# A change to a kernel

A Trainium2 kernel in Tile for eight cores. Each change is traced through the code before it is run; then its result is given, and at the end why.

## The inputs

From the reference program:

~~~python
kernel_name = 'mk_xattn_ffn_d1_seqx_r4_0c28ee'
~~~

The reference program's inputs, by name, type and shape, before any split over the cores:

~~~text
x: bfloat16 [8, 256, 256]
ctx_1024: bfloat16 [8, 256, 256]
L0_xattn_Wq: bfloat16 [256, 256]
L0_xattn_bq: bfloat16 [256]
L0_xattn_Wk: bfloat16 [256, 256]
L0_xattn_bk: bfloat16 [256]
L0_xattn_Wv: bfloat16 [256, 256]
L0_xattn_bv: bfloat16 [256]
L0_xattn_Wo: bfloat16 [256, 256]
L0_xattn_bo: bfloat16 [256]
L0_ffn_Wr: bfloat16 [8, 256]
L0_ffn_W1: bfloat16 [8, 1024, 256]
L0_ffn_b1: bfloat16 [8, 1024]
L0_ffn_W2: bfloat16 [8, 256, 1024]
L0_ffn_b2: bfloat16 [8, 256]
~~~

## The kernel

This version passes the check below.

~~~python
from concourse import mybir
from concourse.masks import make_identity
BF = mybir.dt.bfloat16
F32 = mybir.dt.float32
I32 = mybir.dt.int32
U32 = mybir.dt.uint32
A = mybir.AluOpType
AF = mybir.ActivationFunctionType
AX = mybir.AxisListType
E = mybir.EngineType
SAFE2 = 16.0 * 60.0 * 60.0
ALL = ("core_a", "core_b", "hbm")
def input_shard_spec():
    return {"x": (ALL, None, None), "ctx_1024": (ALL, None, None)}
def kernel(tc, ins, outs):
    nc = tc.nc
    out = outs[0]
    x = ins["x"][0]
    ctx = ins["ctx_1024"][0]
    Wq, Wk, Wv, Wo = (ins[f"L0_xattn_W{c}"][:, :] for c in "qkvo")
    bq, bv, bo = (ins[f"L0_xattn_b{c}"] for c in "qvo")
    Wr = ins["L0_ffn_Wr"][:, :]
    W1, b1 = ins["L0_ffn_W1"], ins["L0_ffn_b1"]
    W2, b2 = ins["L0_ffn_W2"], ins["L0_ffn_b2"]
    V, S, G, T = nc.vector, nc.scalar, nc.gpsimd, nc.tensor
    with (
        tc.sbuf_pool(name="const", bufs=1) as cp,
        tc.sbuf_pool(name="work", bufs=2) as wp,
        tc.psum_pool(name="ps", bufs=1) as pp,
        tc.manual_schedule(engines={E.PE, E.Activation, E.DVE, E.Pool}),
    ):
        BUFS = {"t": 3, "m": 1, "o": 1, "h": 2, "y": 1}
        def ps(tag, shape, dt, name):
            return pp.tile(shape, dt, name=name, tag=tag, bufs=BUFS[tag])
        ctxT = cp.tile([128, 2, 256], BF, name="ctxT")
        WvT = cp.tile([128, 2, 256], BF, name="WvT")
        WoT = cp.tile([128, 2, 256], BF, name="WoT")
        W1T = [cp.tile([128, 2, 1024], BF, name=f"W1T{e}") for e in range(8)]
        W2T = [cp.tile([128, 8, 256], BF, name=f"W2T{e}") for e in range(8)]
        xin = [cp.tile([128, 256], BF, name=f"xin{t}") for t in range(2)]
        Wqn = cp.tile([128, 2, 256], BF, name="Wqn")
        Wkn = cp.tile([128, 2, 256], BF, name="Wkn")
        Wrn = cp.tile([8, 256], BF, name="Wrn")
        b1n = cp.tile([64, 128], BF, name="b1n")
        b2n = cp.tile([8, 256], BF, name="b2n")
        bvo = cp.tile([1, 2, 256], BF, name="bvo")
        bpad = cp.tile([1, 16, 32], BF, name="bpad")
        ident = cp.tile([128, 128], BF, name="ident")
        r2 = "(t p) c -> p t c"
        S.dma_start(xin[0][:], x[0:128, :])
        S.dma_start(Wkn[:], Wk.rearrange(r2, p=128))
        S.dma_start(Wqn[:], Wq.rearrange(r2, p=128))
        S.dma_start(xin[1][:], x[128:256, :])
        nc.sync.dma_start_transpose(ctxT[:], ctx)
        nc.sync.dma_start_transpose(WvT[:], Wv)
        nc.sync.dma_start_transpose(WoT[:], Wo)
        for e in range(8):
            nc.sync.dma_start_transpose(W1T[e][:], W1[e])
            nc.sync.dma_start_transpose(W2T[e][:], W2[e])
        wz = cp.tile([128, 256], BF, name="wz")
        V.memset(wz[:], 0.0)
        make_identity(nc, ident[:])
        V.memset(bpad[:, :, 16:32], 0.0)
        G.dma_start(bpad[:, :, 0:16], bq[:].rearrange("(o h d) -> o h d", o=1, d=16))
        iota_i = cp.tile([128, 8], I32, name="iota_i")
        G.iota(iota_i[:], pattern=[[1, 8]], base=0, channel_multiplier=0)
        G.dma_start(bvo[:, 0, :], bv[:].unsqueeze(0))
        G.dma_start(bvo[:, 1, :], bo[:].unsqueeze(0))
        G.dma_start(Wrn[:], Wr)
        G.dma_start(b1n[:], b1[:, :].rearrange("e (t m) -> (e t) m", m=128))
        mhalf = cp.tile([128, 1], F32, name="mhalf")
        V.memset(mhalf[:], -0.5)
        ones = cp.tile([1, 256], BF, name="ones")
        V.memset(ones[:], 1.0)
        WkP = cp.tile([128, 2, 16, 32], BF, name="WkP")
        V.memset(WkP[:, :, :, 16:32], 0.0)
        WqP = cp.tile([128, 2, 16, 32], BF, name="WqP")
        V.memset(WqP[:, :, :, 16:32], 0.0)
        Vaug = cp.tile([128, 2, 16, 17], BF, name="Vaug")
        V.memset(Vaug[:, :, :, 16:17], 1.0)
        colones = cp.tile([128, 1], BF, name="colones")
        V.memset(colones[:], 1.0)
        blk = cp.tile([128, 4], BF, name="blk")
        V.memset(blk[:], 0.0)
        for j in range(4):
            V.memset(blk[32 * j : 32 * j + 32, j : j + 1], 1.0)
        identF = cp.tile([128, 128], F32, name="identF")
        V.tensor_copy(identF[:], ident[:])
        iota8 = cp.tile([128, 8], F32, name="iota8")
        V.tensor_copy(iota8[:], iota_i[:])
        dz = wp.tile([128, 1], F32, name="dz")
        S.copy(dz[:], mhalf[:])
        wu = ps("y", [128, 256], F32, "wu")
        for i in range(18):
            T.matmul(wu[:], wz[:, 0:128], wz[:], start=True, stop=True)
        def pad_tr(nat, nm):
            p = ps("t", [128, 2, 2, 128], BF, "p" + nm)
            for c in range(2):
                for o in range(2):
                    T.transpose(p[:, c, o, :], nat[:, o, c * 128 : c * 128 + 128], ident[:])
            return p
        def pad_copy(p, dst):
            v = [p[:, c].rearrange("p o (h d) -> p (o h) d", d=16) for c in range(2)]
            V.tensor_copy(dst[:, 0, :, 0:16], v[0])
            S.copy(dst[:, 1, :, 0:16], v[1])
        def wslice(w, c, g):
            return w[:, c, 4 * g : 4 * g + 4, :].rearrange("p a b -> p (a b)")
        def q_mm(o, t, g, last=True):
            T.matmul(o, bpad[:, 4 * g : 4 * g + 4, :].rearrange("o a b -> o (a b)"), ones[:, 0:128], start=True, stop=False)
            for c in range(2):
                T.matmul(o, wslice(WqP, c, g), xnT[t][:, c, :], start=False, stop=(last and c == 1))
        def ln_stats(src, nm):
            st = wp.tile([128, 6], F32, name="st" + nm)
            mv = wp.tile([128, 2], F32, name="mv" + nm)
            ve = wp.tile([128, 1], F32, name="ve" + nm)
            rs = wp.tile([128, 1], F32, name="rs" + nm)
            V.bn_stats(st[:], src[:])
            V.bn_aggr(mv[:], st[:])
            V.tensor_scalar(ve[:], mv[:, 1:2], 1e-5, None, op0=A.add)
            G.tensor_tensor(rs[:], ve[:], mhalf[:], op=A.pow)
            return mv, rs
        def ln_apply(dst, src, mv, rs):
            V.tensor_scalar(dst[:], src[:], mv[:, 0:1], rs[:, 0:1], op0=A.subtract, op1=A.mult)
        KT = cp.tile([128, 4, 256], BF, name="KT")
        xnT = [cp.tile([128, 2, 128], BF, name=f"xnT{t}") for t in range(2)]
        QT = [cp.tile([128, 4, 128], BF, name=f"QT{t}") for t in range(2)]
        xn = [cp.tile([128, 256], BF, name=f"xn{t}") for t in range(2)]
        def k_mm(gp):
            kp = ps("h", [128, 2, 256], F32, "kp")
            for i in range(2):
                for c in range(2):
                    T.matmul(kp[:, i, :], wslice(WkP, c, 2 * gp + i), ctxT[:, c, :], start=(c == 0), stop=(c == 1))
            return kp
        def x_tr(t):
            xp = ps("t", [128, 2, 128], BF, "xp")
            for c in range(2):
                T.transpose(xp[:, c, :], xn[t][:, c * 128 : c * 128 + 128], ident[:])
            return xp
        a0 = ln_stats(xin[0], "a0")
        pk = pad_tr(Wkn, "wk")
        pad_copy(pk, WkP)
        pq = pad_tr(Wqn, "wq")
        ln_apply(xn[0], xin[0], *a0)
        xp0 = x_tr(0)
        S.copy(xnT[0][:], xp0[:])
        pad_copy(pq, WqP)
        k0 = k_mm(0)
        V.tensor_copy(KT[:, 0:2, :], k0[:])
        k1 = k_mm(1)
        qp0 = [ps("y", [128, 2, 128], F32, "qp0"), ps("m", [128, 2, 128], F32, "qp1")]
        for gp in range(2):
            for i in range(2):
                q_mm(qp0[gp][:, i, :], 0, 2 * gp + i)
            if gp == 0:
                S.copy(QT[0][:, 0:2, :], qp0[0][:])
        V.tensor_copy(QT[0][:, 2:4, :], qp0[1][:])
        S.copy(KT[:, 2:4, :], k1[:])
        PT = [cp.tile([128, 16, 2, 128], BF, name=f"PT{t}") for t in range(2)]
        Ops = [None, None]
        def st_mm(dst, n, q):
            g0, j = 2 * (n // 4), n % 4
            r = slice(32 * j, 32 * j + 32)
            for i in range(2):
                for k in range(2):
                    T.matmul(dst[:, i, k, :], KT[r, g0 + i, k * 128 : k * 128 + 128], q[r, i, :], start=True, stop=True)
        def st(t, n):
            g0 = 2 * (n // 4)
            tp = ps("t", [128, 2, 2, 128], F32, "tp")
            st_mm(tp, n, QT[t][:, g0 : g0 + 2, :])
            return tp
        def ex(t, n, tp):
            h0 = 8 * (n // 4) + n % 4
            return S.activation(PT[t][:, h0 : h0 + 5 : 4, :, :], tp[:], AF.Exp, scale=0.25)
        def pv(t, n):
            h0 = 8 * (n // 4) + n % 4
            for h in (h0, h0 + 4):
                for k in range(2):
                    T.matmul(Ops[t][:, h, 0:17], PT[t][:, h, k, :], Vaug[:, k, h, :], start=(k == 0), stop=(k == 1))
        def true_max_attention(t):
            negI = wp.tile([128, 128], BF, name="negI")
            V.tensor_scalar(negI[:], ident[:], -1.0, None, op0=A.mult)
            onerow = wp.tile([128, 128], BF, name="onerow")
            V.memset(onerow[:], 1.0)
            stg = wp.tile([128, 4, 128], BF, name="stg")
            V.memset(stg[:], 0.0)
            for gp in range(2):
                g0 = 2 * gp
                for j in range(4):
                    sp = ps("h", [128, 2, 256], F32, "sp")
                    r = slice(32 * j, 32 * j + 32)
                    for i in range(2):
                        T.matmul(sp[:, i, :], QT[t][r, g0 + i, :], KT[r, g0 + i, :], start=True, stop=True)
                    V.tensor_reduce(stg[:, g0 : g0 + 2, 32 * j], sp[:], axis=AX.X, op=A.max)
                mT = ps("y", [128, 2, 128], F32, "mT")
                for i in range(2):
                    T.matmul(mT[:, i, :], stg[:, g0 + i, :], negI[:], start=True, stop=True)
                ms = wp.tile([128, 2, 128], BF, name="ms")
                V.tensor_copy(ms[:], mT[:])
                for j in range(4):
                    tp = ps("m", [128, 2, 2, 128], F32, "tpm")
                    r = slice(32 * j, 32 * j + 32)
                    for i in range(2):
                        for k in range(2):
                            T.matmul(tp[:, i, k, :], KT[r, g0 + i, k * 128 : k * 128 + 128], QT[t][r, g0 + i, :], start=True, stop=False)
                            T.matmul(tp[:, i, k, :], onerow[r, :], ms[r, i, :], start=False, stop=True)
                    ex(t, 4 * gp + j, tp)
                    pv(t, 4 * gp + j)
        tps = {}
        for n in range(2):
            tps[0, n] = st(0, n)
            ex(0, n, tps[0, n])
        a1 = ln_stats(xin[1], "a1")
        for k in range(2):
            vp = ps("h", [128, 256], F32, "vp")
            for c in range(2):
                T.matmul(vp[:], ctxT[:, c, k * 128 : k * 128 + 128], WvT[:, c, :], start=(c == 0), stop=(c == 1))
            V.tensor_copy(Vaug[:, k, :, 0:16], vp[:].rearrange("p (h d) -> p h d", d=16))
        tps[0, 2] = st(0, 2)
        ex(0, 2, tps[0, 2])
        ln_apply(xn[1], xin[1], *a1)
        Ops[0] = ps("o", [128, 16, 32], F32, "Ops0")
        pv(0, 0)
        tps[0, 3] = st(0, 3)
        ex(0, 3, tps[0, 3])
        xp1 = ps("m", [128, 2, 128], BF, "xp1")
        for c in range(2):
            T.transpose(xp1[:, c, :], xn[1][:, c * 128 : c * 128 + 128], ident[:])
        V.tensor_copy(xnT[1][:], xp1[:])
        KS = wp.tile([128, 4, 256], BF, name="KS")
        V.tensor_tensor(KS[:], KT[:], KT[:], op=A.mult)
        pv(0, 1)
        tps[0, 4] = st(0, 4)
        ex(0, 4, tps[0, 4])
        qp1 = ps("y", [128, 4, 128], F32, "qpB")
        for g in range(4):
            q_mm(qp1[:, g, :], 1, g)
        V.tensor_copy(QT[1][:], qp1[:])
        QS = [wp.tile([128, 4, 128], BF, name=f"QS{t}") for t in range(2)]
        for t in range(2):
            V.tensor_tensor(QS[t][:], QT[t][:], QT[t][:], op=A.mult)
        pv(0, 2)
        tps[0, 5] = st(0, 5)
        ex(0, 5, tps[0, 5])
        nrm = ps("m", [128, 4, 4, 4], F32, "nrm")
        for g in range(4):
            for k in range(2):
                T.matmul(nrm[:, k, g, :], KS[:, g, k * 128 : k * 128 + 128], blk[:], start=True, stop=True)
        for t in range(2):
            for g in range(4):
                T.matmul(nrm[:, 2 + t, g, :], QS[t][:, g, :], blk[:], start=True, stop=True)
        nm = wp.tile([128, 2], F32, name="nm")
        V.tensor_reduce(nm[:], nrm[:].rearrange("p (a b) g j -> p a (b g j)", a=2), axis=AX.X, op=A.max)
        pv(0, 3)
        tps[0, 6] = st(0, 6)
        ex(0, 6, tps[0, 6])
        nt = ps("m", [1, 2, 128], F32, "nt")
        for i in range(2):
            T.matmul(nt[:, i, :], nm[:, i : i + 1], identF[:], start=True, stop=True)
        n2 = wp.tile([1, 2], F32, name="n2")
        V.tensor_reduce(n2[:], nt[:], axis=AX.X, op=A.max)
        bnd = wp.tile([1, 1], F32, name="bnd")
        V.tensor_tensor(bnd[:], n2[:, 0:1], n2[:, 1:2], op=A.mult)
        flag = wp.tile([1, 1], I32, name="flag")
        V.tensor_scalar(flag[:], bnd[:], SAFE2, None, op0=A.is_gt)
        pv(0, 4)
        tps[0, 7] = st(0, 7)
        ex(0, 7, tps[0, 7])
        boX = cp.tile([1, 256], BF, name="boX")
        WrT = cp.tile([128, 2, 8], F32, name="WrT")
        b1T = cp.tile([128, 64], F32, name="b1T")
        cps = ps("h", [128, 2], F32, "cps")
        for c in range(2):
            T.matmul(cps[:, c : c + 1], bvo[:, 0, c * 128 : c * 128 + 128], ones[:, 0:1], start=True, stop=True)
        colb = wp.tile([128, 2], BF, name="colb")
        V.tensor_copy(colb[:], cps[:])
        wrp = ps("h", [128, 2, 8], BF, "wrp")
        for c in range(2):
            T.transpose(wrp[:, c, :], Wrn[:, c * 128 : c * 128 + 128], ident[0:8, 0:8])
        V.tensor_copy(WrT[:], wrp[:])
        b1p = ps("m", [128, 64], BF, "b1p")
        T.transpose(b1p[:], b1n[:], ident[0:64, 0:64])
        V.tensor_copy(b1T[:], b1p[:])
        G.dma_start(b2n[:], b2[:, :])
        pv(0, 5)
        tps[1, 0] = st(1, 0)
        bop = ps("h", [1, 256], F32, "bop")
        T.matmul(bop[:], colb[:, 0:1], WoT[:, 0, :], start=True, stop=False)
        T.matmul(bop[:], colb[:, 1:2], WoT[:, 1, :], start=False, stop=False)
        T.matmul(bop[:], ones[:, 0:1], bvo[:, 1, :], start=False, stop=True)
        V.tensor_copy(boX[:], bop[:])
        pv(0, 6)
        tps[1, 1] = st(1, 1)
        pv(0, 7)
        tps[1, 2] = st(1, 2)
        unsafe = nc.values_load(flag[0:1, 0:1], min_val=0, max_val=1, engines=[E.PE, E.DVE, E.Activation])
        with tc.If(unsafe != 0):
            true_max_attention(0)
        x1 = [cp.tile([128, 256], F32, name=f"x1{t}") for t in range(2)]
        x2 = [cp.tile([128, 256], F32, name=f"x2{t}") for t in range(2)]
        x2T = [cp.tile([128, 2, 128], BF, name=f"x2T{t}") for t in range(2)]
        x2F = [cp.tile([128, 2, 128], F32, name=f"x2F{t}") for t in range(2)]
        wgt = [cp.tile([128, 8], F32, name=f"wgt{t}") for t in range(2)]
        acc = [cp.tile([128, 256], F32, name=f"acc{t}") for t in range(2)]
        OT = [cp.tile([128, 2, 128], BF, name=f"OT{t}") for t in range(2)]
        On = [cp.tile([128, 256], BF, name=f"On{t}") for t in range(2)]
        def tail_norm(t):
            rec = wp.tile([128, 16], F32, name="rec")
            V.reciprocal(rec[:], Ops[t][:, :, 16])
            V.tensor_tensor(
                On[t][:].rearrange("p (h d) -> p h d", d=16),
                Ops[t][:, :, 0:16],
                rec[:].unsqueeze(2).to_broadcast([128, 16, 16]),
                op=A.mult,
            )
        def tail_tr(t):
            op_ = ps("m", [128, 2, 128], BF, "op_")
            for c in range(2):
                T.transpose(op_[:, c, :], On[t][:, c * 128 : c * 128 + 128], ident[:])
            V.tensor_copy(OT[t][:], op_[:])
        def tail_wo(t):
            xo = ps("m", [128, 256], F32, "xo")
            T.matmul(xo[:], ones[:, 0:128], boX[:], start=True, stop=False)
            for c in range(2):
                T.matmul(xo[:], OT[t][:, c, :], WoT[:, c, :], start=False, stop=(c == 1))
            V.tensor_tensor(x1[t][:], xo[:], xin[t][:], op=A.add)
            return ln_stats(x1[t], f"b{t}")
        def tail_x2(t):
            xp = ps("m", [128, 2, 128], F32, "xp2")
            for c in range(2):
                T.transpose(xp[:, c, :], x2[t][:, c * 128 : c * 128 + 128], identF[:])
            V.tensor_copy(x2T[t][:], xp[:])
            V.tensor_copy(x2F[t][:], xp[:])
        def route_a(t):
            lg = ps("m", [128, 8], F32, "lg")
            for c in range(2):
                T.matmul(lg[:], x2F[t][:, c, :], WrT[:, c, :], start=(c == 0), stop=(c == 1))
            sc = wp.tile([128, 8], F32, name="sc")
            m8 = wp.tile([128, 8], F32, name="m8")
            i8 = wp.tile([128, 8], U32, name="i8")
            V.tensor_copy(sc[:], lg[:])
            V.max(m8[:], sc[:])
            V.max_index(i8[:], m8[:], sc[:])
            d = wp.tile([128, 1], F32, name="d")
            V.tensor_tensor(d[:], m8[:, 1:2], m8[:, 0:1], op=A.subtract)
            fi = wp.tile([128, 2], F32, name="fi")
            V.tensor_copy(fi[:], i8[:, 0:2])
            return d, fi
        def route_b(t, d, fi):
            th = wp.tile([128, 1], F32, name="th")
            S.activation(th[:], d[:], AF.Tanh, scale=0.5)
            w12 = wp.tile([128, 2], F32, name="w12")
            V.tensor_scalar(w12[:, 0:1], th[:], -0.5, 0.5, op0=A.mult, op1=A.add)
            V.tensor_scalar(w12[:, 1:2], th[:], 0.5, 0.5, op0=A.mult, op1=A.add)
            oh = wp.tile([128, 2, 8], F32, name="oh")
            for k in range(2):
                V.tensor_scalar(oh[:, k, :], iota8[:], fi[:, k : k + 1], w12[:, k : k + 1], op0=A.is_equal, op1=A.mult)
            V.tensor_tensor(wgt[t][:], oh[:, 0, :], oh[:, 1, :], op=A.add)
            wgb = wp.tile([128, 8], BF, name=f"wgb{t}")
            V.tensor_copy(wgb[:], wgt[t][:])
            return wgb
        def route_c(t, wgb):
            wTp = ps("m", [8, 128], BF, "wTp")
            T.transpose(wTp[:], wgb[:], ident[:])
            wT = wp.tile([8, 128], BF, name="wT")
            V.tensor_copy(wT[:], wTp[:])
            return wT
        def route_d(t, wT):
            b2p = ps("m", [128, 256], F32, "b2p")
            T.matmul(b2p[:], wT[:], b2n[:], start=True, stop=True)
            V.tensor_tensor(acc[t][:], b2p[:], x1[t][:], op=A.add)
        def s1(n):
            tps[1, n] = st(1, n)
        def e1(n):
            ex(1, n, tps[1, n])
        tail_norm(0)
        e1(0)
        s1(3)
        e1(1)
        Ops[1] = ps("o", [128, 16, 32], F32, "Ops1")
        tail_tr(0)
        pv(1, 0)
        s1(4)
        e1(2)
        bq0 = tail_wo(0)
        pv(1, 1)
        s1(5)
        e1(3)
        pv(1, 2)
        s1(6)
        e1(4)
        pv(1, 3)
        s1(7)
        e1(5)
        e1(6)
        e1(7)
        for n in range(4, 8):
            pv(1, n)
        ln_apply(x2[0], x1[0], *bq0)
        with tc.If(unsafe != 0):
            true_max_attention(1)
        fin = [cp.tile([128, 256], BF, name=f"fin{t}") for t in range(2)]
        warm = wp.tile([128, 1], F32, name="warm")
        S.activation(warm[:], mhalf[:], AF.Gelu)
        def w1_half(t, e, hT, half):
            ph = ps("h", [128, 4, 128], F32, "ph")
            for i in range(4):
                m = 4 * half + i
                for c in range(2):
                    T.matmul(ph[:, i, :], W1T[e][:, c, m * 128 : m * 128 + 128], x2T[t][:, c, :], start=(c == 0), stop=(c == 1))
            if half == 0:
                for i in range(4):
                    S.activation(hT[:, i, :], ph[:, i, :], AF.Gelu, bias=b1T[:, e * 8 + i : e * 8 + i + 1])
            else:
                hb = wp.tile([128, 4, 128], F32, name="hb")
                V.tensor_tensor(hb[:], ph[:], b1T[:, e * 8 + 4 : e * 8 + 8].unsqueeze(2).to_broadcast([128, 4, 128]), op=A.add)
                S.activation(hT[:, 4:8, :], hb[:], AF.Gelu)
        def w2_mm(t, e, hT):
            py = ps("y", [128, 256], F32, "py")
            for m in range(8):
                T.matmul(py[:], hT[:, m, :], W2T[e][:, m, :], start=(m == 0), stop=(m == 7))
            return py
        def w2_acc(t, e, py, last):
            dst = fin if last else acc
            V.scalar_tensor_tensor(dst[t][:], py[:], wgt[t][:, e : e + 1], acc[t][:], op0=A.mult, op1=A.add)
        box = {}
        tail_x2(0)
        def f0():
            box["r0"] = route_a(0)
        def f1():
            box["wgb0"] = route_b(0, *box["r0"])
        def f2():
            tail_tr(1)
        def f3():
            box["wT0"] = route_c(0, box["wgb0"])
        def f4():
            box["b1"] = tail_wo(1)
        def f5():
            route_d(0, box["wT0"])
        def f6():
            ln_apply(x2[1], x1[1], *box["b1"])
        def f7():
            tail_x2(1)
        def f8():
            box["r1"] = route_a(1)
        def f9():
            box["wgb1"] = route_b(1, *box["r1"])
        def f10():
            box["wT1"] = route_c(1, box["wgb1"])
        def f11():
            route_d(1, box["wT1"])
        side = {
            (0, 0): [f0, lambda: tail_norm(1)],
            (0, 1): [f1, f2],
            (0, 2): [],
            (1, 0): [f3, f4],
            (1, 1): [f5],
            (1, 2): [],
            (2, 0): [f6],
            (2, 1): [f7],
            (3, 0): [f8],
            (3, 1): [f9],
            (4, 0): [f10],
            (4, 1): [f11],
        }
        order = [(0, 0), (0, 1), (0, 2), (0, 3), (1, 0), (1, 1), (1, 2), (1, 3), (0, 4), (0, 5), (1, 4), (0, 6), (0, 7), (1, 5), (1, 6), (1, 7)]
        prev = None
        for u, (t, e) in enumerate(order):
            hT = wp.tile([128, 8, 128], BF, name="hT")
            for half in range(2):
                w1_half(t, e, hT, half)
                for f in side.get((u, half), ()):
                    f()
            if prev is not None:
                py = w2_mm(*prev)
                w2_acc(prev[0], prev[1], py, prev[1] == 7)
            prev = (t, e, hT)
        py = w2_mm(*prev)
        w2_acc(1, 7, py, True)
        every = [cp.tile([128, 8, 256], BF, name=f"every{t}") for t in range(2)]
        ov = out[:, :, :].rearrange("r (t p) h -> t p r h", p=128)
        for t in range(2):
            G.tensor_copy(every[t][:, 0, 0:8], fin[0][:, 0:8])
        with tc.collective(replica_groups=[list(range(8))], shared_outs=[every[0][:], every[1][:]], sems=2) as cc:
            for t in range(2):
                cc.remote_dma_broadcast_einops(every[t][:], fin[t][:], remote_sem=cc.sems[t], repeat="R p f -> S p R f")
                cc.wait_inc(cc.sems[t], 16, acquire=[every[t][:]])
                nc.sync.dma_start(ov[t], every[t][:])
~~~

## The check

Each version is built for the chip and then run in the instruction-level simulator with its race detector on. The run must end, and the outputs must be finite and agree with the reference within bounds. A version can fail by a data race, a semaphore race, a deadlock, NaN or inf, wrong values, a read of memory that it has not written, or a refusal by the build. The simulator fills memory that was never written with NaN and refuses most reads of bytes that still belong to an earlier tile. Tile gives a tile its slot at its first write; tiles of one tag take their slots in the order in which the code first writes them, while other ready work may be reordered; a deadlock over slots is found when the kernel is built.

## Change 1, to the kernel above

~~~diff
--- before.py
+++ after.py
@@ -29,7 +29,7 @@
         tc.psum_pool(name="ps", bufs=1) as pp,
         tc.manual_schedule(engines={E.PE, E.Activation, E.DVE, E.Pool}),
     ):
-        BUFS = {"t": 3, "m": 1, "o": 1, "h": 2, "y": 1}
+        BUFS = {"t": 3, "m": 2, "o": 1, "h": 2, "y": 1, "w": 1}
         def ps(tag, shape, dt, name):
             return pp.tile(shape, dt, name=name, tag=tag, bufs=BUFS[tag])
         ctxT = cp.tile([128, 2, 256], BF, name="ctxT")
@@ -50,7 +50,6 @@
         S.dma_start(xin[0][:], x[0:128, :])
         S.dma_start(Wkn[:], Wk.rearrange(r2, p=128))
         S.dma_start(Wqn[:], Wq.rearrange(r2, p=128))
-        S.dma_start(xin[1][:], x[128:256, :])
         nc.sync.dma_start_transpose(ctxT[:], ctx)
         nc.sync.dma_start_transpose(WvT[:], Wv)
         nc.sync.dma_start_transpose(WoT[:], Wo)
@@ -64,6 +63,7 @@
         G.dma_start(bpad[:, :, 0:16], bq[:].rearrange("(o h d) -> o h d", o=1, d=16))
         iota_i = cp.tile([128, 8], I32, name="iota_i")
         G.iota(iota_i[:], pattern=[[1, 8]], base=0, channel_multiplier=0)
+        G.dma_start(xin[1][:], x[128:256, :])
         G.dma_start(bvo[:, 0, :], bv[:].unsqueeze(0))
         G.dma_start(bvo[:, 1, :], bo[:].unsqueeze(0))
         G.dma_start(Wrn[:], Wr)
@@ -90,19 +90,20 @@
         V.tensor_copy(iota8[:], iota_i[:])
         dz = wp.tile([128, 1], F32, name="dz")
         S.copy(dz[:], mhalf[:])
-        wu = ps("y", [128, 256], F32, "wu")
-        for i in range(18):
-            T.matmul(wu[:], wz[:, 0:128], wz[:], start=True, stop=True)
+        wu = ps("w", [128, 256], F32, "wu")
+        def warm_pe(n):
+            for _ in range(n):
+                T.matmul(wu[:], wz[:, 0:128], wz[:], start=True, stop=True)
+        warm_pe(14)
         def pad_tr(nat, nm):
             p = ps("t", [128, 2, 2, 128], BF, "p" + nm)
             for c in range(2):
                 for o in range(2):
                     T.transpose(p[:, c, o, :], nat[:, o, c * 128 : c * 128 + 128], ident[:])
             return p
-        def pad_copy(p, dst):
-            v = [p[:, c].rearrange("p o (h d) -> p (o h) d", d=16) for c in range(2)]
-            V.tensor_copy(dst[:, 0, :, 0:16], v[0])
-            S.copy(dst[:, 1, :, 0:16], v[1])
+        def pad_copy(p, dst, c, eng):
+            v = p[:, c].rearrange("p o (h d) -> p (o h) d", d=16)
+            (eng.copy if eng is S else eng.tensor_copy)(dst[:, c, :, 0:16], v)
         def wslice(w, c, g):
             return w[:, c, 4 * g : 4 * g + 4, :].rearrange("p a b -> p (a b)")
         def q_mm(o, t, g, last=True):
@@ -125,6 +126,8 @@
         xnT = [cp.tile([128, 2, 128], BF, name=f"xnT{t}") for t in range(2)]
         QT = [cp.tile([128, 4, 128], BF, name=f"QT{t}") for t in range(2)]
         xn = [cp.tile([128, 256], BF, name=f"xn{t}") for t in range(2)]
+        KS = cp.tile([128, 4, 256], BF, name="KS")
+        QS = [cp.tile([128, 4, 128], BF, name=f"QS{t}") for t in range(2)]
         def k_mm(gp):
             kp = ps("h", [128, 2, 256], F32, "kp")
             for i in range(2):
@@ -138,23 +141,27 @@
             return xp
         a0 = ln_stats(xin[0], "a0")
         pk = pad_tr(Wkn, "wk")
-        pad_copy(pk, WkP)
+        pad_copy(pk, WkP, 0, V)
+        pad_copy(pk, WkP, 1, S)
+        ln_apply(xn[0], xin[0], *a0)
+        a1 = ln_stats(xin[1], "a1")
+        k0 = k_mm(0)
+        S.copy(KT[:, 0:2, :], k0[:])
         pq = pad_tr(Wqn, "wq")
-        ln_apply(xn[0], xin[0], *a0)
         xp0 = x_tr(0)
-        S.copy(xnT[0][:], xp0[:])
-        pad_copy(pq, WqP)
-        k0 = k_mm(0)
-        V.tensor_copy(KT[:, 0:2, :], k0[:])
+        pad_copy(pq, WqP, 0, V)
+        V.tensor_copy(xnT[0][:], xp0[:])
+        pad_copy(pq, WqP, 1, V)
         k1 = k_mm(1)
-        qp0 = [ps("y", [128, 2, 128], F32, "qp0"), ps("m", [128, 2, 128], F32, "qp1")]
-        for gp in range(2):
-            for i in range(2):
-                q_mm(qp0[gp][:, i, :], 0, 2 * gp + i)
-            if gp == 0:
-                S.copy(QT[0][:, 0:2, :], qp0[0][:])
-        V.tensor_copy(QT[0][:, 2:4, :], qp0[1][:])
         S.copy(KT[:, 2:4, :], k1[:])
+        G.tensor_tensor(KS[:], KT[:], KT[:], op=A.mult)
+        def q_all(t):
+            for gp, tag in enumerate("ym"):
+                qp = ps(tag, [128, 2, 128], F32, f"qp{gp}")
+                for i in range(2):
+                    q_mm(qp[:, i, :], t, 2 * gp + i)
+                V.tensor_copy(QT[t][:, 2 * gp : 2 * gp + 2, :], qp[:])
+        q_all(0)
         PT = [cp.tile([128, 16, 2, 128], BF, name=f"PT{t}") for t in range(2)]
         Ops = [None, None]
         def st_mm(dst, n, q):
@@ -197,7 +204,7 @@
                 ms = wp.tile([128, 2, 128], BF, name="ms")
                 V.tensor_copy(ms[:], mT[:])
                 for j in range(4):
-                    tp = ps("m", [128, 2, 2, 128], F32, "tpm")
+                    tp = ps("t", [128, 2, 2, 128], F32, "tpm")
                     r = slice(32 * j, 32 * j + 32)
                     for i in range(2):
                         for k in range(2):
@@ -206,41 +213,31 @@
                     ex(t, 4 * gp + j, tp)
                     pv(t, 4 * gp + j)
         tps = {}
-        for n in range(2):
-            tps[0, n] = st(0, n)
-            ex(0, n, tps[0, n])
-        a1 = ln_stats(xin[1], "a1")
+        def se(t, n):
+            tps[t, n] = st(t, n)
+            ex(t, n, tps[t, n])
+        se(0, 0)
         for k in range(2):
             vp = ps("h", [128, 256], F32, "vp")
             for c in range(2):
                 T.matmul(vp[:], ctxT[:, c, k * 128 : k * 128 + 128], WvT[:, c, :], start=(c == 0), stop=(c == 1))
             V.tensor_copy(Vaug[:, k, :, 0:16], vp[:].rearrange("p (h d) -> p h d", d=16))
-        tps[0, 2] = st(0, 2)
-        ex(0, 2, tps[0, 2])
+        se(0, 1)
         ln_apply(xn[1], xin[1], *a1)
+        se(0, 2)
         Ops[0] = ps("o", [128, 16, 32], F32, "Ops0")
-        pv(0, 0)
-        tps[0, 3] = st(0, 3)
-        ex(0, 3, tps[0, 3])
+        V.tensor_tensor(QS[0][:], QT[0][:], QT[0][:], op=A.mult)
         xp1 = ps("m", [128, 2, 128], BF, "xp1")
         for c in range(2):
             T.transpose(xp1[:, c, :], xn[1][:, c * 128 : c * 128 + 128], ident[:])
         V.tensor_copy(xnT[1][:], xp1[:])
-        KS = wp.tile([128, 4, 256], BF, name="KS")
-        V.tensor_tensor(KS[:], KT[:], KT[:], op=A.mult)
+        se(0, 3)
+        pv(0, 0)
+        q_all(1)
+        V.tensor_tensor(QS[1][:], QT[1][:], QT[1][:], op=A.mult)
+        se(0, 4)
         pv(0, 1)
-        tps[0, 4] = st(0, 4)
-        ex(0, 4, tps[0, 4])
-        qp1 = ps("y", [128, 4, 128], F32, "qpB")
-        for g in range(4):
-            q_mm(qp1[:, g, :], 1, g)
-        V.tensor_copy(QT[1][:], qp1[:])
-        QS = [wp.tile([128, 4, 128], BF, name=f"QS{t}") for t in range(2)]
-        for t in range(2):
-            V.tensor_tensor(QS[t][:], QT[t][:], QT[t][:], op=A.mult)
-        pv(0, 2)
-        tps[0, 5] = st(0, 5)
-        ex(0, 5, tps[0, 5])
+        warm_pe(2)
         nrm = ps("m", [128, 4, 4, 4], F32, "nrm")
         for g in range(4):
             for k in range(2):
@@ -248,23 +245,23 @@
         for t in range(2):
             for g in range(4):
                 T.matmul(nrm[:, 2 + t, g, :], QS[t][:, g, :], blk[:], start=True, stop=True)
-        nm = wp.tile([128, 2], F32, name="nm")
+        nm = wp.tile([128, 2], BF, name="nm")
         V.tensor_reduce(nm[:], nrm[:].rearrange("p (a b) g j -> p a (b g j)", a=2), axis=AX.X, op=A.max)
-        pv(0, 3)
-        tps[0, 6] = st(0, 6)
-        ex(0, 6, tps[0, 6])
+        se(0, 5)
+        pv(0, 2)
+        warm_pe(2)
         nt = ps("m", [1, 2, 128], F32, "nt")
         for i in range(2):
-            T.matmul(nt[:, i, :], nm[:, i : i + 1], identF[:], start=True, stop=True)
+            T.matmul(nt[:, i, :], nm[:, i : i + 1], ident[:], start=True, stop=True)
         n2 = wp.tile([1, 2], F32, name="n2")
         V.tensor_reduce(n2[:], nt[:], axis=AX.X, op=A.max)
         bnd = wp.tile([1, 1], F32, name="bnd")
         V.tensor_tensor(bnd[:], n2[:, 0:1], n2[:, 1:2], op=A.mult)
         flag = wp.tile([1, 1], I32, name="flag")
         V.tensor_scalar(flag[:], bnd[:], SAFE2, None, op0=A.is_gt)
-        pv(0, 4)
-        tps[0, 7] = st(0, 7)
-        ex(0, 7, tps[0, 7])
+        se(0, 6)
+        pv(0, 3)
+        warm_pe(2)
         boX = cp.tile([1, 256], BF, name="boX")
         WrT = cp.tile([128, 2, 8], F32, name="WrT")
         b1T = cp.tile([128, 64], F32, name="b1T")
@@ -277,21 +274,23 @@
         for c in range(2):
             T.transpose(wrp[:, c, :], Wrn[:, c * 128 : c * 128 + 128], ident[0:8, 0:8])
         V.tensor_copy(WrT[:], wrp[:])
+        se(0, 7)
+        pv(0, 4)
         b1p = ps("m", [128, 64], BF, "b1p")
         T.transpose(b1p[:], b1n[:], ident[0:64, 0:64])
         V.tensor_copy(b1T[:], b1p[:])
         G.dma_start(b2n[:], b2[:, :])
+        warm_pe(2)
+        tps[1, 0] = st(1, 0)
         pv(0, 5)
-        tps[1, 0] = st(1, 0)
         bop = ps("h", [1, 256], F32, "bop")
         T.matmul(bop[:], colb[:, 0:1], WoT[:, 0, :], start=True, stop=False)
         T.matmul(bop[:], colb[:, 1:2], WoT[:, 1, :], start=False, stop=False)
         T.matmul(bop[:], ones[:, 0:1], bvo[:, 1, :], start=False, stop=True)
         V.tensor_copy(boX[:], bop[:])
+        tps[1, 1] = st(1, 1)
         pv(0, 6)
-        tps[1, 1] = st(1, 1)
         pv(0, 7)
-        tps[1, 2] = st(1, 2)
         unsafe = nc.values_load(flag[0:1, 0:1], min_val=0, max_val=1, engines=[E.PE, E.DVE, E.Activation])
         with tc.If(unsafe != 0):
             true_max_attention(0)
@@ -372,37 +371,43 @@
             tps[1, n] = st(1, n)
         def e1(n):
             ex(1, n, tps[1, n])
+        e1(0)
+        e1(1)
         tail_norm(0)
-        e1(0)
+        s1(2)
+        e1(2)
         s1(3)
-        e1(1)
+        e1(3)
+        warm_pe(4)
+        tail_tr(0)
         Ops[1] = ps("o", [128, 16, 32], F32, "Ops1")
-        tail_tr(0)
         pv(1, 0)
         s1(4)
-        e1(2)
+        e1(4)
+        warm_pe(2)
         bq0 = tail_wo(0)
         pv(1, 1)
         s1(5)
-        e1(3)
+        e1(5)
         pv(1, 2)
+        warm_pe(2)
         s1(6)
-        e1(4)
+        e1(6)
         pv(1, 3)
+        warm_pe(3)
         s1(7)
-        e1(5)
-        e1(6)
         e1(7)
+        ln_apply(x2[0], x1[0], *bq0)
         for n in range(4, 8):
             pv(1, n)
-        ln_apply(x2[0], x1[0], *bq0)
+            warm_pe(2)
         with tc.If(unsafe != 0):
             true_max_attention(1)
         fin = [cp.tile([128, 256], BF, name=f"fin{t}") for t in range(2)]
         warm = wp.tile([128, 1], F32, name="warm")
         S.activation(warm[:], mhalf[:], AF.Gelu)
         def w1_half(t, e, hT, half):
-            ph = ps("h", [128, 4, 128], F32, "ph")
+            ph = ps("ht"[half], [128, 4, 128], F32, "ph")
             for i in range(4):
                 m = 4 * half + i
                 for c in range(2):
@@ -423,7 +428,9 @@
             dst = fin if last else acc
             V.scalar_tensor_tensor(dst[t][:], py[:], wgt[t][:, e : e + 1], acc[t][:], op0=A.mult, op1=A.add)
         box = {}
+        warm_pe(2)
         tail_x2(0)
+        warm_pe(3)
         def f0():
             box["r0"] = route_a(0)
         def f1():
@@ -463,19 +470,21 @@
             (4, 1): [f11],
         }
         order = [(0, 0), (0, 1), (0, 2), (0, 3), (1, 0), (1, 1), (1, 2), (1, 3), (0, 4), (0, 5), (1, 4), (0, 6), (0, 7), (1, 5), (1, 6), (1, 7)]
-        prev = None
+        hTs = []
+        def run_w2(u):
+            t, e = order[u]
+            w2_acc(t, e, w2_mm(t, e, hTs[u]), e == 7)
         for u, (t, e) in enumerate(order):
-            hT = wp.tile([128, 8, 128], BF, name="hT")
+            hTs.append(wp.tile([128, 8, 128], BF, name="hT", bufs=4))
             for half in range(2):
-                w1_half(t, e, hT, half)
+                w1_half(t, e, hTs[u], half)
                 for f in side.get((u, half), ()):
                     f()
-            if prev is not None:
-                py = w2_mm(*prev)
-                w2_acc(prev[0], prev[1], py, prev[1] == 7)
-            prev = (t, e, hT)
-        py = w2_mm(*prev)
-        w2_acc(1, 7, py, True)
+            if 1 <= u < 14:
+                run_w2(u - 1)
+        run_w2(13)
+        run_w2(14)
+        run_w2(15)
         every = [cp.tile([128, 8, 256], BF, name=f"every{t}") for t in range(2)]
         ov = out[:, :, :].rearrange("r (t p) h -> t p r h", p=128)
         for t in range(2):
~~~

### Trace

1. The hunks, in order.
 - `BUFS`: tag m goes from 1 to 2 and a tag w:1 appears.
 - The load of `xin[1]` moves from the Activation queue to the Pool queue.
 - `wu` moves from tag y to tag w, and `warm_pe(n)` repeats its matmul at many places.
 - `pad_copy` handles one half on a named engine.
 - `KS` and `QS` move to `cp`, and `KS` is computed on GpSimd.
 - The prologue is reordered, and `q_all` uses half-size tiles in y and m.
 - `tpm` moves from m to t.
 - `se` merges `st` and `ex`, with `pv` later.
 - `nm` becomes BF and is multiplied by `ident`.
 - `s1(2)` moves behind the first `If`.
 - `ph` uses h for half 0 and t for half 1.
 - `hT` gets `bufs=4`, and `run_w2` replaces `prev`.

2. Operands of the GpSimd square. `G.tensor_tensor(KS[:], KT[:], KT[:], op=A.mult)` has SBUF operands only, so GpSimd may run it. `KT[:, 0:2, :]` is written by `S.copy` from `k0` and `KT[:, 2:4, :]` by `S.copy` from `k1`, both above it. The first reader of `KS` is the `nrm` loop, far below. Tile adds the cross-engine waits, so every byte is written first.

3. Does any early read precede its write?
 - `k_mm(0)` reads `WkP`, whose halves come from `pad_copy(pk, WkP, 0, V)` and `pad_copy(pk, WkP, 1, S)`; lanes 16:32 come from the memset.
 - `q_all(0)` reads `WqP` and `xnT[0]`, both written by V above.
 - `ln_stats(xin[1], "a1")` follows the Pool DMA.
 - `q_all(1)` follows the copy into `xnT[1]`, and `QS[1]` follows `q_all(1)`.
 - `pv(0, 0)` follows both `Vaug` copies and `se(0, 0)`.

4. `nm` as BF: is the reduction refused? It is a maximum, so no sum accumulates in low precision; `stg`, also BF, takes the same kind of reduction in `true_max_attention`. The matmul then has BF on both sides. Rounding moves the bound by under one percent, and the flag only picks between two forms of the same softmax. This closes.

5. Slots of tag t, three of them. The prologue writes `pk`, `pq`, `xp0`; `se(0,0)` then needs the slot of `pk`, whose two readers stand before it. At the first `If`, `tps[1, 0]` and `tps[1, 1]` are unread because `e1(0)` comes later. They hold two slots and the third belonged to `tps[0, 7]`, read by `ex(0,7)`. The eight `tpm` tiles inside the `If` can each use that one, since `ex` precedes the next `tpm`. With `s1(2)` still ahead of the `If`, no slot would be left; it now stands after `tail_norm(0)`. No cycle here.

6. The FFN loop. At u=1, `run_w2(0)` runs after `f5` has written `acc[0]`, and `wgt[0]` is from `f1` at (0,1). At u=5, `run_w2(4)` is the first t=1 unit; `f11` at (4,1) has written `acc[1]`. At u=13, `run_w2(12)` is (0,7) and writes `fin[0]`. u=14 and u=15 run no W2; then 13, 14, 15 follow, the last writing `fin[1]`. Live `hT` tiles at u=15 are 13, 14 and 15, within four slots. Every unit runs once.

7. SBUF. `hT` gains two slots of 2 KiB, while `KS` and `QS` leave a double-buffered pool for single copies. `KS` falls from 4 KiB to 2 and the two `QS` from 4 to 2, so growth is about zero.

8. Warm-up matmuls against accumulation. `warm_pe` uses `start=True`. The Trainium skill (PSUM) states that such a matmul clears the written-bits of the whole 2 KiB bank on the quadrants written. The PE order is manual, and no `warm_pe` call stands between the first and last matmul of a group. `py`'s eight matmuls are contiguous. Even a shared bank would not lose a partial sum.

9. PSUM space. Before the change: t 3 + m 1 + o 1 + h 2 + y 1 = 8 slots. The largest tiles were 2 KiB in each tag (`tpm` in m, `qpB` in y). That is 16 KiB, exactly the eight banks per partition that the Trainium skill's PSUM page gives. After the change: t 3 + m 2 + o 1 + h 2 + y 1 + w 1 = 10 slots.

10. Do ten slots fit by being smaller?
 - m now holds at most `[128, 2, 128]` F32, that is 2×128×4 = 1024 bytes; `xo`, `b2p`, `xp2` and `nt` are also 1024.
 - y holds 1024-byte tiles: `qp0`, `mT`, `py`.
 - w holds `wu`, 1024 bytes.
 - t, o and h hold 2048 bytes.
 - In raw bytes: 6×2048 + 2×1024 + 1024 + 1024 = 16384. That fits exactly, but only if two half-size slots share one bank.

11. May they share? Tile pads each of these PSUM tiles to one bank, and two live ones never share one. Under that rule the 1024-byte tiles cost 2048 each, so the pool asks 10×2048 = 20480 bytes against 16384. No printed argument of `tc.psum_pool(name="ps", bufs=1)` or `pp.tile` turns the padding off. The excess is two banks on every schedule, before any instruction runs.

12. The counter-evidence: `tpm` left m and `qpB` was split, so nothing over 1 KiB remains in m, y or w. The arithmetic lands exactly on 16 KiB, which suggests packing was intended. If the pool did pack, the same-bank pairs (`wu` writes beside DVE reads of y or m) would need bank-level ordering. Allocator lines that would settle it are not printed.

13. Weighing. Data flow, slot order and loop indices close. The remaining fault is the PSUM total: ten bank-padded slots for eight banks, certain under the stated padding and met at allocation. A refusal for lack of PSUM space is the forecast; the doubt is whether half-bank tags are packed.

Verdict before the run: the build refuses it (chance of passing: 40 in 100).

### Result

The version was refused by the build.

~~~text
ValueError: Not enough space for pool "ps" with 20 kb per partition, max_allocated=0 in MemoryType.PSUM. There was 8 banks left
Pool allocated at kernel.py:36
~~~

## Trying a fix

Steps 9 and 11 found it: the ten slots of `BUFS` at one bank each are the message's 20 kb, against its 8 banks left. Two must go: `m` returns to one, and `w` goes once each `warm_pe` call takes a short-lived `y` tile.

~~~diff
--- before.py
+++ after.py
@@ -30,5 +30,5 @@
         tc.manual_schedule(engines={E.PE, E.Activation, E.DVE, E.Pool}),
     ):
-        BUFS = {"t": 3, "m": 2, "o": 1, "h": 2, "y": 1, "w": 1}
+        BUFS = {"t": 3, "m": 1, "o": 1, "h": 2, "y": 1}
         def ps(tag, shape, dt, name):
             return pp.tile(shape, dt, name=name, tag=tag, bufs=BUFS[tag])
@@ -91,6 +91,6 @@
         dz = wp.tile([128, 1], F32, name="dz")
         S.copy(dz[:], mhalf[:])
-        wu = ps("w", [128, 256], F32, "wu")
         def warm_pe(n):
+            wu = ps("y", [128, 256], F32, "wu")
             for _ in range(n):
                 T.matmul(wu[:], wz[:, 0:128], wz[:], start=True, stop=True)
~~~

The slots become 3+1+1+2+1 = 8 banks, 16 KiB. Every `m` or `y` tile has its last reader in the code before the next tile of its tag is written, and `wu` has no reader, so one slot each makes no cycle. The new risk is slot turnover in `y` around the two `If` blocks; the hidden one is `tpm` reusing the single free `t` slot while `tps[1, 0]` and `tps[1, 1]` are live. Both look sound. Chance of passing: 82 in 100.

The patched version deadlocked.

~~~text
concourse.bass_interp.DeadlockException: Deadlock detected!
Tile tpm_509 (needed by I-481, BassTileConditionalBlock from kernel.py::295) is waiting for a slot of tag 't' of pool 'ps' (bufs=3); only 2 of that tag's slots are held (by tp_442, tp_456), but this control-flow block can't start until as many are free as its body uses.
If the tiles on a line above must be live at the same time, raise bufs= for their tag or give some of them another tag.
Core 0, ins I-658, InstActivation from kernel.py::180 deadlocked waiting for instruction I-481, BassTileConditionalBlock from kernel.py::295 to start in instruction I-658
Core 0, ins I-659, InstActivation from kernel.py::180 deadlocked waiting for instruction I-658, InstActivation from kernel.py::180 to start in instruction I-659
[cut]
~~~

### A second try, on top of the first

The first try cured its fault: the pool is built, and a second fault that the refusal hid now shows. The message says that `tpm_509`, needed by the block at kernel.py::295, waits for tag `t` with `bufs=3`, two of its slots held by `tp_442` and `tp_456`. Those are likely `tps[1, 0]` and `tps[1, 1]`, written before the first `If` and read only by `e1(0)` and `e1(1)` after it. As the message puts it, this block can't start until as many slots of `t` are free as its body uses. The body's eight `tpm` tiles evidently count for more than the one free slot, so step 5 fails, and the readers wait for the block. Moving `tpm` from `m` to `t` set it off. It needs a tag with no tile live across the block: `m`, whose last tile `b1p` is already read. More `bufs` for `t` would exceed eight banks.

~~~diff
--- before.py
+++ after.py
@@ -205,5 +205,5 @@
                 V.tensor_copy(ms[:], mT[:])
                 for j in range(4):
-                    tp = ps("t", [128, 2, 2, 128], F32, "tpm")
+                    tp = ps("m", [128, 2, 2, 128], F32, "tpm")
                     r = slice(32 * j, 32 * j + 32)
                     for i in range(2):
~~~

In PSUM the block now asks for free slots of `m`, `h` and `y` only, and `b1p`, `bop` and the last `wu` are finished before it, so it can start with both `tps` tiles live. Before the second `If` the last `m` tile is `xo`, read above it. `tpm` is 2 KiB, one bank, so the total stays at eight. What remains is a fault later in the run, in the reordered tail or the FFN loop, which has not been shown to finish. Chance of passing: 86 in 100.

The patched version passed the check.

The run confirms eight bank-sized slots and a first `If` block that can start; the patched version was not run on a chip. The patch cures both faults. It gives up the second `m` slot, the long-lived `wu` and the move of `tpm`. From the code, moving the `y` tiles into `m` at `bufs` 2 would also total eight, untried. The first try's "Both look sound" was false for `tpm` in `t`.

## Why change 1 failed

The rule that decides the refusal is the padding of each PSUM slot to a whole bank, together with the eight banks of 2 KiB per partition that the Trainium skill's PSUM page gives. The reported size shows that half-size tags are not packed. Before the change the tags filled the eight banks exactly, with `wu` in `y`.

The second fault has its own rule. A control-flow block is scheduled as one unit and starts only when as many slots of each tag are free as its body uses for the tiles that it first writes, so tiles that stay live across it must leave that many free. One slot that could be reused in turn inside the block was not enough for `tpm`. Before the change three `t` tiles were live across the first `If`, and this was safe because `tpm` had another tag, `m`, with no live tile.

On a chip. The build refuses this version, so no program exists and nothing reaches a chip.

The trace in hindsight. Steps 9 and 11 decided the refusal, and they hold. Step 12 left open whether half-size tags are packed, and named allocator lines that are not printed; the reported 20 kb settles it, because packing would have given 16 kb. The stated chance of 40 rested on that doubt.

Step 5 does not hold where it lets the eight `tpm` tiles take turns in one `t` slot and concludes "No cycle here": the first try's run deadlocked there. Step 13 repeats the error where it says that slot order closes and takes the PSUM total for the one remaining fault. The patched version passed with the change's data flow and FFN order in place, which agrees with what steps 2 to 4 and step 6 conclude about them.

To carry over. When a change adds a PSUM tag or raises a tag's `bufs`, count slots over all tags as whole 2 KiB banks, however small the tiles, and compare the count with eight. When it changes the tag of a tile inside an `If`, adds such a tile, or changes which tiles stay live across the block, check for each tag that the body uses which tiles stay live across it: the slots that its body uses for the tiles that it first writes must be free before it starts.
